# A change to a kernel

A Trainium2 kernel in raw Bass. Each change is traced through the code before it is run; then its result is given, and at the end why.

## The inputs

From the reference program:

~~~python
kernel_name = 'mk_perceiver_d2_seqx_r2_c9a521'
~~~

The reference program's inputs, by name, type and shape:

~~~text
x: float32 [8, 64, 512]
ctx_1024: float32 [8, 512, 512]
mask_BxS2_ik0: int32 [8, 512]
L0_xattn_ln_gamma: float32 [512]
L0_xattn_ln_beta: float32 [512]
L0_xattn_w_q: float32 [512, 1024]
L0_xattn_w_kv: float32 [512, 2048]
L0_xattn_w_out: float32 [1024, 512]
L0_xattn_b_out: float32 [512]
L0_xattn_gate: float32 [1]
L0_attn_Wq: float32 [512, 512]
L0_attn_Wk: float32 [512, 512]
L0_attn_Wv: float32 [512, 512]
L0_attn_Wo: float32 [512, 512]
L0_attn_W_gamma: float32 [16]
L0_attn_b_gamma: float32 [16]
L0_attn_W_lambda: float32 [16]
L0_attn_b_lambda: float32 [16]
L0_ffn_positions: int32 [512]
L0_ffn_theta: float32 [32]
L0_ffn_gamma1: float32 [512]
L0_ffn_gamma2: float32 [512]
L0_ffn_q_w: float32 [512, 1024]
L0_ffn_q_b: float32 [1024]
L0_ffn_k_w: float32 [512, 1024]
L0_ffn_k_b: float32 [1024]
L0_ffn_v_w: float32 [512, 1024]
L0_ffn_v_b: float32 [1024]
L0_ffn_o_w: float32 [1024, 512]
L0_ffn_o_b: float32 [512]
L0_ffn_router_w: float32 [512, 31]
L0_ffn_router_b: float32 [31]
L0_ffn_sh_w1: float32 [512, 512]
L0_ffn_sh_b1: float32 [512]
L0_ffn_sh_w2: float32 [512, 512]
L0_ffn_sh_b2: float32 [512]
L0_ffn_re_w1: float32 [31, 512, 512]
L0_ffn_re_b1: float32 [31, 512]
L0_ffn_re_w2: float32 [31, 512, 512]
L0_ffn_re_b2: float32 [31, 512]
L1_xattn_Wq: float32 [512, 512]
L1_xattn_bq: float32 [512]
L1_xattn_Wk: float32 [512, 512]
L1_xattn_bk: float32 [512]
L1_xattn_Wv: float32 [512, 512]
L1_xattn_bv: float32 [512]
L1_xattn_Wo: float32 [512, 512]
L1_xattn_bo: float32 [512]
L1_attn_Wq: float32 [512, 512]
L1_attn_Wk: float32 [512, 512]
L1_attn_Wv: float32 [512, 512]
L1_attn_Wo: float32 [512, 512]
L1_attn_Wig: float32 [512, 4]
L1_attn_big: float32 [4]
L1_attn_Wfg: float32 [512, 4]
L1_attn_bfg: float32 [4]
L1_attn_norm_w: float32 [4, 128]
L1_attn_Wdown: float32 [512, 512]
L1_ffn_gate_w: float32 [512, 16]
L1_ffn_gate_b: float32 [16]
L1_ffn_w1: float32 [16, 512, 704]
L1_ffn_b1: float32 [16, 704]
L1_ffn_w3: float32 [16, 512, 704]
L1_ffn_b3: float32 [16, 704]
L1_ffn_w2: float32 [16, 704, 512]
L1_ffn_b2: float32 [16, 512]
L1_ffn_sw1: float32 [512, 1408]
L1_ffn_sb1: float32 [1408]
L1_ffn_sw3: float32 [512, 1408]
L1_ffn_sb3: float32 [1408]
L1_ffn_sw2: float32 [1408, 512]
L1_ffn_sb2: float32 [512]
~~~

## The kernel

This version passes the check below. Parts that the changes do not touch are left out, as marked.

~~~python
from contextlib import ExitStack
import concourse.bass as bass
from concourse import mybir
import numpy as np
P = 128
F32 = mybir.dt.float32
F32R = mybir.dt.float32r
I32 = mybir.dt.int32
U32 = mybir.dt.uint32
ALU = mybir.AluOpType
ACT = mybir.ActivationFunctionType
AX_X = mybir.AxisListType.X
NSEQ, SEQ, DIM, CTX = 8, 64, 512, 512
TOK = NSEQ * SEQ
NT = TOK // P
KT = DIM // P
# ... lines 17 to 47 left out
        self.queue, self.emit, self.after = queue, emit, after
# ... lines 49 to 89 left out
            elif s.awaited:
                ins.then_inc(self.sem, 1)
            at += 1
        return at
    def _skip(self, eng, begin, end, seen):
        before, skipped = self.steps[begin].reached, self.steps[end].reached - self.steps[begin].reached
        if skipped:
            if before:
                eng.wait_ge(self.sem, before)
            eng.sem_inc(self.sem, skipped)
        streams = {}
        for s in self.steps[begin:end]:
            if isinstance(s, Transfer) and s.stand_in is None and not s.local:
                streams.setdefault(id(s.stream), []).append(s)
            elif isinstance(s, Transfer) and s.stand_in and self.steps[begin].inner:
                self._wait(eng, s.after, seen)
                s.stand_in(eng).then_inc(s.stream.sem, 16)
        for ts in streams.values():
            if ts[0].count > 16:
                eng.wait_ge(ts[0].stream.sem, ts[0].count - 16)
            eng.sem_inc(ts[0].stream.sem, 16 * len(ts))
class BeginIf(Step):
    inner = False
class EndIf(Step):
    pass
class Stream:
    def __init__(self, sem):
        self.sem, self.total = sem, 0
class Transfer(Step):
    def __init__(self, issuer, stream, emit, after):
        Step.__init__(self, stream, emit, after)
        stream.total += 16
        self.stream, self.count = stream, stream.total
        self.stand_in = None
        self.local = False
def transfer(issuer, stream, emit, *after):
    t = Transfer(issuer, stream, emit, [s for s in after if s is not None])
    for s in t.after:
        s.awaited = True
    issuer.steps.append(t)
    return t
class Ring:
    def __init__(self, buffers):
        self.buffers, self.read, self.n = buffers, [None] * len(buffers), 0
        self.closed = ()
    def take(self, i=None):
        if i is None:
            while self.n % len(self.buffers) in self.closed:
                self.n += 1
            i = self.n % len(self.buffers)
            self.n += 1
        return i, self.buffers[i], self.read[i]
    def free(self, i, step):
        self.read[i] = step
def build_program(nc, A, out_dram):
    ctx = ExitStack()
    def sbuf(name, shape, dt=F32):
        return ctx.enter_context(nc.sbuf_tensor(name, shape, dt))
    x = sbuf("x_tok", [P, NT, DIM])
    xn = sbuf("xn_tok", [P, NT, DIM])
    xnT = sbuf("xnT", [P, KT, TOK])
    cols = sbuf("cols", [P, NCOLS])
    rows = sbuf("rows", [P, NROWS])
    ident = sbuf("ident", [P, P])
    mask_ij = sbuf("mask_ij", [P, P])
    mask_ji = sbuf("mask_ji", [P, P])
    upto = sbuf("upto", [P, P])
    small = sbuf("small", [P, 1024])
    NW = 8
    SPLIT_SLOT = 4
    SPLIT_ARENA = (8 - (NW - SPLIT_SLOT)) * SLOT
    with nc.sbuf_tensor("below_split", [P, SPLIT_SLOT * SLOT], F32):
        with nc.sbuf_tensor("split", [P, 8, KT, DIM], F32R) as split:
            pass
    wmem = sbuf("weights", [P, NW * SLOT])
    wslots = [wmem[:, i * SLOT:(i + 1) * SLOT] for i in range(NW)]
    ARENA = 23424
    EXPERTS_END = ARENA - 4 * DIM - 3 * KT * CTX
    arena = sbuf("arena", [P, ARENA])
    banks = [ctx.enter_context(nc.psum_tensor(f"bank{i}", [P, 512], F32)) for i in range(8)]
    def sem(name):
        return ctx.enter_context(nc.semaphore(name))
    pe, dve, act, pool, sp = (Queue(sem("s_" + n)) for n in ("tensor", "vector", "scalar", "gpsimd", "sync"))
    compute = (pe, dve, act, pool)
    def col(name, j=0, n=1, lo=0, hi=P):
        a = COLS[name][0] + j
        return cols[lo:hi, a:a + n]
    def row(name, j=0, n=None):
        a, w = ROWS[name]
        return rows[:, a + j:a + j + (w if n is None else n)]
    def over_last(ap, n):
        return ap.unsqueeze(2).to_broadcast([ap.shape[0], ap.shape[1], n])
    def over_middle(ap, n):
        return ap.unsqueeze(1).to_broadcast([ap.shape[0], n, ap.shape[1]])
    class Layout:
        def __init__(self, first=0):
            self.at = first
        def __call__(self, *shape):
            n = 1
            for d in shape:
                n *= d
            assert self.at + n <= ARENA, (self.at, n)
            v = arena[:, self.at:self.at + n]
            self.at += n
            if len(shape) == 2:
                v = v.rearrange("p (a b) -> p a b", a=shape[0])
            if len(shape) == 3:
                v = v.rearrange("p (a b c) -> p a b c", a=shape[0], b=shape[1])
            return v
    def stage_end():
        last = [next(s for s in reversed(q.steps) if not isinstance(s, (BeginIf, EndIf))) for q in compute]
        fence.clear()
        fence.extend(last)
        for q in compute:
            q(lambda e: e.nop(), *last)
# ... lines 205 to 232 left out
    wring = Ring(wslots)
    class Weight:
        def __init__(self, name, chunk, slot=None):
            self.i, buf, read = wring.take(slot)
            assert read != "held", name
            self.view = buf.rearrange("p (k n) -> p k n", k=KT)
            src = A[name][chunk]
            self.landed = transfer(sp, wstreams[self.i], lambda e: e.dma_start(buf, src), read)
# ... lines 241 to 329 left out
    class FeatureMajor:
        def __init__(self, src, dst, ring, affine=False):
            self.src, self.dst, self.ring, self.affine = src, dst, ring, affine
            self.banks = [ring.take() for _ in range(KT)]
        def tile(self, i, written):
            for k, (_, bank, free) in enumerate(self.banks):
# ... lines 336 to 338 left out
        def finish(self):
            dst, done = self.dst, []
            for k, (bi, bank, _) in enumerate(self.banks):
# ... lines 342 to 350 left out
                done.append(c)
            return done
    def to_feature_major(src, dst, ring, written, affine=False):
# ... lines 354 to 370 left out
    def multiply_and_normalise(srcT, nk, weights, finish, norm, src, *after):
        written, normed = [], []
        f = FeatureMajor(src, xnT, Ring(banks[4:8]))
        for i, step in multiply(srcT, nk, weights, Ring(banks[0:3]), finish, *after):
# ... lines 375 to 382 left out
    def cross_attention(layer, head_dim, scale, load_weights, q_affine, masked, meanwhile=None):
# ... lines 384 to 386 left out
        L = Layout(SPLIT_ARENA)
        qT = L(tiles, TOK)
        kT1, v1 = L(KT, CTX), L(CTX // P, DIM)
        qblk = [L(P) for _ in range(2)]
        if layer == 1:
            assert L.at <= EXPERTS_END
            L = Layout(EXPERTS_END)
# ... lines 394 to 399 left out
        banks_p, banks_s = Ring(banks[0:3]), Ring(banks[3:5])
        banks_t, banks_o = Ring(banks[5:6]), Ring(banks[6:8])
# ... lines 402 to 416 left out
        def split_weights(part, name, w):
            for k in range(KT):
                a = split_tile(split_k if name == "k" else split_v, w.view, k, w.landed,
                               kv_read.get(part * NSEQ - 1), *entered)
            w.release(a)
            weights_split[name, part] = a
# ... lines 423 to 440 left out
        def kv_groups(c):
            done, part = [], c // NSEQ
            ctx2 = split_ctx[c % 2]
            def key_group(m):
                bi, bank, free = banks_p.take()
                s = multiply_split(bank, lambda a, k: split_k[a][:, k, m * P:(m + 1) * P],
                                   lambda b, k: ctx2[b][:, k, :], free, ctx_split[c], weights_split["k", part])
# ... lines 448 to 453 left out
                done.append(o)
                kv_read[c] = s
            def value_group(t):
                bi, bank, free = banks_p.take()
                s = multiply_split(bank, lambda a, k: ctx2[a][:, k, t * P:(t + 1) * P],
                                   lambda b, k: split_v[b][:, k, :], free, ctx_split[c], weights_split["v", part])
# ... lines 460 to 465 left out
                done.append(o)
                kv_read[c] = s
            kv_ready[c] = done
# ... lines 469 to 471 left out
        def plain_groups(ring):
            done = kv_ready[0] = []
            w_k, w_v = first_weights
            def key_group(m):
# ... lines 476 to 478 left out
                done.append(act(lambda e: e.activation(kT[0][:, m, :], bank[:, :], ACT.Identity, bias=col("bk", m)),
                                s, load_cols))
                ring.free(bi, done[-1])
            def value_group(t):
# ... lines 483 to 485 left out
                done.append(act(lambda e: e.copy(v[0][:, t, :], bank[:, :]), s))
                ring.free(bi, done[-1])
# ... lines 488 to 508 left out
        def attend(w_q, xnT_ready):
            zero = [pool(lambda e, z=z: e.memset(z, 0.0)) for z in qblk]
            q_done, s = [], None
            for m in range(tiles):
                bi, bank, free = banks_p.take()
                w = w_q[m // 4]
                s = project_into(bank[:, :], w, (m % 4) * P, P, lambda k: xnT[:, k, :], free, *xnT_ready)
                if q_affine:
                    c = act(lambda e, m=m, bank=bank: e.activation(qT[:, m, :], bank[:, :], ACT.Identity,
                                                                   bias=col("bq", m)), s, load_cols)
                else:
                    c = act(lambda e, m=m, bank=bank: e.copy(qT[:, m, :], bank[:, :]), s)
# ... lines 521 to 531 left out
            blk_ring, score_ring, prob_ring, probT_ring = Ring(qblk), Ring(scores), Ring(prob), Ring(probT)
            def unit_scores(c, u):
# ... lines 534 to 537 left out
                a = pool(lambda e: e.tensor_copy(blk[r0:r1, 0:SEQ], qT[r0:r1, tile, b * SEQ:(b + 1) * SEQ]),
                         q_done[tile], free, zero[ji])
                a = pool(lambda e: e.tensor_copy(blk[r1:r1 + head_dim, SEQ:P],
                                                 qT[r1:r1 + head_dim, tile, b * SEQ:(b + 1) * SEQ]),
# ... lines 542 to 582 left out
            def unit_values(c, u):
# ... lines 584 to 593 left out
                for h in range(2):
                    lo = r0 + h * head_dim
                    hi = lo + head_dim
                    dst = qT[lo:hi, tile, b * SEQ:(b + 1) * SEQ]
                    src = bank[lo:hi, h * SEQ:(h + 1) * SEQ]
                    if q_affine:
                        o = dve(lambda e, dst=dst, src=src, lo=lo, hi=hi: e.tensor_scalar(
                            dst, src, col("bv", m, 1, lo, hi), None, ALU.add), s, load_cols)
# ... lines 602 to 639 left out
            return qT, last_o
# ... lines 641 to 651 left out
    def self_attention_inputs(weights, feature_major, token_major, ring, xnT_ready):
        done = {}
        for n, dst in feature_major.items():
            w = weights[n]
            for m in range(KT):
                bi, bank, free = ring.take()
                s = project_into(bank[:, :], w, m * P, P, lambda k: xnT[:, k, :], free, *xnT_ready)
                c = act(lambda e, m=m, bank=bank, dst=dst: e.copy(dst[:, m, :], bank[:, :]), s)
                ring.free(bi, c)
                done[n] = c
            w.release(s)
        for n, dst in token_major.items():
            w = weights[n]
            for i in range(NT):
                bi, bank, free = ring.take()
                s = project_tokens(bank[:, :], lambda k, i=i: xnT[:, k, i * P:(i + 1) * P], w, 0, DIM, free,
                                   *xnT_ready)
                c = dve(lambda e, i=i, bank=bank, dst=dst: e.tensor_copy(dst[:, i, :], bank[:, :]), s)
                ring.free(bi, c)
                done[n] = c
            w.release(s)
        return done
# ... lines 674 to 679 left out
    class Experts:
        def __init__(self, layer, n, chosen, hidden_tiles, last_rows, L):
# ... lines 682 to 699 left out
            self.gather_ring = Ring(list(range(4)))
# ... lines 701 to 828 left out
        def run(self, weights, activate, L, first_weights, then=None, meanwhile=None):
# ... lines 830 to 837 left out
            ring_t, ring_up, ring_down = Ring(banks[0:2]), Ring(banks[2:6]), Ring(banks[6:8])
            gather_ring, out_ring, long_ring = self.gather_ring, Ring(list(range(3))), Ring(list(range(3)))
            tok_ring, hid_ring = Ring(self.tokT), Ring(self.hid)
            stage_end()
# ... lines 842 to 853 left out
            def transpose_rows(got, dst, free, gather_ring=gather_ring):
                gi, src, landed = got
                bi, bank, bfree = ring_t.take()
# ... lines 857 to 861 left out
                ring_t.free(bi, c)
                return c
            def up(ex, w_up, tokT, tok_ready, hid, hid_free, width):
                per_bank = 512 // width
                done = []
                for m0 in range(0, ht, per_bank):
# ... lines 868 to 876 left out
                    for m in ms:
                        o, r = (m - m0) * width, self.rows_of[m]
                        done.append(activate(hid[0:r, m, :], m, r, width, [b[0:r, o:o + width] for _, b, _ in got],
                                             [s for _, _, s in got], ex, hid_free))
                    for bi, _, _ in got:
                        ring_up.free(bi, done[-1])
                for w in w_up:
                    w.release(s)
                return done, s
# ... lines 886 to 911 left out
            for ex in range(self.n):
                w_up, w2 = first_weights[ex] if ex < len(first_weights) else weights(ex)
                hi, hid, hfree = hid_ring.take()
                done, s = up(ex, w_up, tokT, tok_ready, hid, hfree, P)
# ... lines 916 to 925 left out
                pend = (ex, 0, hid, 0, done, w2, hi)
# ... lines 927 to 948 left out
            def stored():
                return [t for t in out_ring.read if t is not None]
            first_stored = stored()
            with only_if(self.over[0:1, self.n:self.n + 1], self.over_ready):
# ... lines 953 to 957 left out
                for ex in range(self.n):
                    with only_if(self.over[0:1, ex:ex + 1], inner=True):
# ... lines 960 to 965 left out
                        done, _ = up(ex, w_up, self.tokT_long, tok_ready, self.hid_long, free, 3 * P)
                        for c in range(1, CHUNKS):
                            s = down(ex, c, self.hid_long, (c - 1) * P, done, w2, zeroed)
# ... lines 969 to 971 left out
            if meanwhile:
                meanwhile([next(s for s in reversed(q.steps) if not isinstance(s, (BeginIf, EndIf, Transfer)))
                           for q in (pe, act, dve)], first_stored + stored())
            combine(expert_out[layer], self.first_at, self.first_gate, gather_ring, self.gather_streams,
                        self.gather, then, *first_stored)
            return added
    def layer0_cross_attention():
        small_reset()
        def key_value_weights(part):
            return Weight("L0_xattn_w_kv", part), Weight("L0_xattn_w_kv", 2 + part)
        a = []
        def normalise():
            a.extend(transfer(sp, Stream(sem(f"s_x{i}")), lambda e, i=i: e.dma_start(x[:, i, :], A["x"][:, i, :]))
                     for i in range(NT))
            for slot, src in enumerate((x, xn)):
                scaled = [layer_statistics(i, src, slot, a[i]) for i in range(NT)]
                a[:] = [layer_scale(i, src, xn, slot, scaled[i]) for i in range(NT)]
        attend = cross_attention(0, 64, 64 ** -0.5, key_value_weights, False, False, normalise)
        w_q = [Weight("L0_xattn_w_q", c) for c in range(2)]
        load_late()
        xnT_ready = to_feature_major(xn, xnT, Ring(banks[4:8]), a, affine=True)
        oT, o_ready = attend(w_q, xnT_ready)
        w_out = [Weight("L0_xattn_w_out", c) for c in range(2)]
        tanh_gate = small_buf("tanh_gate", 1)
        tg = act(lambda e: e.activation(tanh_gate[:, :], row("gate"), ACT.Tanh), load_rows[0])
        def finish_gated(i, bank, s):
            a = dve(lambda e: e.tensor_tensor(xn[:, i, :], bank[:, :], row("b_out"), ALU.add), s, load_rows[0])
            return dve(lambda e: e.scalar_tensor_tensor(out=x[:, i, :], in0=xn[:, i, :], scalar=tanh_gate[:, 0:1],
                                                        in1=x[:, i, :], op0=ALU.mult, op1=ALU.add), a, tg)
        ready = multiply_and_normalise(oT, 8, w_out, finish_gated, lambda i, a: layer_norm(i, x, xn, 0, a), xn,
                                       o_ready)
        stage_end()
        return ready
    def layer0_linear_attention(ready):
        x_ready, xn_ready, xnT_ready = ready
        small_reset()
        W = {n: Weight("L0_attn_" + n, 0) for n in ("Wk", "Wq", "Wv", "Wo")}
        ring = Ring(banks)
        L = Layout()
        qT, vT, k_tok, yT = L(KT, TOK), L(KT, TOK), L(NT, DIM), L(KT, TOK)
        ksq = L(NT, DIM)
        done = self_attention_inputs(W, {}, {"Wk": k_tok}, ring, xnT_ready)
        G = NT * HEADS
        g = {n: small_buf("g_" + n, G) for n in ("n2", "rn", "sum", "kbar", "zg", "zl", "log", "one_rho", "L", "minus_L", "tmp")}
        def by_head(buf):
            return buf[:, :, :].rearrange("p i (h d) -> p (i h) d", h=HEADS)
        a = pool(lambda e: e.tensor_tensor(ksq[:, :, :], k_tok[:, :, :], k_tok[:, :, :], ALU.mult), done["Wk"])
        a = dve(lambda e: e.tensor_reduce(g["n2"][:, :], by_head(ksq), AX_X, ALU.add), a)
        a = act(lambda e: e.activation(g["rn"][:, :], g["n2"][:, :], ACT.Sqrt), a)
        a = dve(lambda e: e.tensor_scalar(g["rn"][:, :], g["rn"][:, :], 1e-12, None, ALU.max), a)
# ... lines 1022 to 1028 stand in the diff
            a = dve(lambda e: e.tensor_tensor(d3, s3, over_middle(row(w), NT), ALU.mult), a, load_rows[0])
            return dve(lambda e: e.scalar_tensor_tensor(out=d3, in0=d3, scalar=1.0 / 32, in1=over_middle(row(b), NT),
                                                        op0=ALU.mult, op1=ALU.add), a)
        b = gate_logit(g["zg"], "W_gamma", "b_gamma", a)
        a = gate_logit(g["zl"], "W_lambda", "b_lambda", a)
        a = act(lambda e: e.activation(g["zl"][:, :], g["zl"][:, :], ACT.Exp), a)
        b = act(lambda e: e.activation(g["zg"][:, :], g["zg"][:, :], ACT.Exp, scale=-1.0), b)
        a = dve(lambda e: e.tensor_scalar(g["zl"][:, :], g["zl"][:, :], 1.0, None, ALU.add), a)
        b = dve(lambda e: e.tensor_scalar(g["zg"][:, :], g["zg"][:, :], 1.0, None, ALU.add), b)
        a = dve(lambda e: e.tensor_tensor(g["tmp"][:, :], g["zl"][:, :], g["zg"][:, :], ALU.mult), a, b)
# ... lines 1039 to 1044 stand in the diff
        minus_ready = dve(lambda e, bank=bank: e.tensor_copy(g["minus_L"][:, :], bank[:, 0:G]), s)
        L_ready = dve(lambda e: e.tensor_scalar(g["L"][:, :], g["minus_L"][:, :], -1.0, None, ALU.mult), minus_ready)
        ring.free(bi, minus_ready)
        k_ready = pool(lambda e: e.tensor_tensor(by_head(k_tok), by_head(k_tok), over_last(g["one_rho"], 32), ALU.mult),
                       b, k_ready)
        ring_a, ring_l, ring_y = Ring(banks[0:3]), Ring(banks[3:6]), Ring(banks[6:8])
        decay_ring = Ring([L(KT, P) for _ in range(4)])
        def values(i, r, j, di, dec, ready):
            yi, ybank, yfree = ring_y.take()
            for hm in range(KT):
                h = 4 * hm + j
                s = pe(lambda e, hm=hm, h=h: e.matmul(ybank[r:r + 32, hm * P:(hm + 1) * P],
                                                      k_tok[:, i, 32 * h:32 * h + 32], dec[:, hm, :],
                                                      start=True, stop=True), ready, k_ready, yfree)
            decay_ring.free(di, s)
            y_ready = act(lambda e: e.copy(yT[r:r + 32, :, i * P:(i + 1) * P],
                                           ybank[r:r + 32, :].rearrange("p (a b) -> p a b", a=KT)), s)
            ring_y.free(yi, y_ready)
            return y_ready
        def decayed(i, r, j, di, dec, ex, s2, ai, abank):
            a = dve(lambda e: e.tensor_tensor(dec, abank[:, :].rearrange("p (a b) -> p a b", a=KT), dec, ALU.mult),
                    ex, s2)
            ring_a.free(ai, a)
            return lambda: lambda: values(i, r, j, di, dec, a)
        def scores(i, j):
            r = 32 * j
            li, lbank, lfree = ring_l.take()
            for hm in range(KT):
                c = i * HEADS + 4 * hm + j
                s = broadcast_rows(lbank[:, hm * P:(hm + 1) * P], g["L"][:, c:c + 1], L_ready, lfree)
            ai, abank, afree = ring_a.take()
            for hm in range(KT):
                s2 = pe(lambda e, hm=hm: e.matmul(
                    abank[:, hm * P:(hm + 1) * P], vT[r:r + 32, hm, i * P:(i + 1) * P],
                    qT[r:r + 32, hm, i * P:(i + 1) * P], start=True, stop=True),
                        afree, done["Wq"], done["Wv"])
            di, dec, dfree = decay_ring.take()
            for hm in range(KT):
                c = i * HEADS + 4 * hm + j
                a = dve(lambda e, hm=hm, c=c: e.scalar_tensor_tensor(
                    out=dec[:, hm, :], in0=lbank[:, hm * P:(hm + 1) * P], scalar=g["minus_L"][:, c:c + 1],
                    in1=mask_ji[:, :], op0=ALU.add, op1=ALU.add), s, dfree, masks_ready, minus_ready)
            ring_l.free(li, a)
            ex = act(lambda e: e.activation(dec, dec, ACT.Exp), a)
            return lambda: decayed(i, r, j, di, dec, ex, s2, ai, abank)
        y_ready = pipeline([lambda i=i, j=j: scores(i, j) for i in range(NT) for j in range(4)])
        ready = multiply_and_normalise(yT, 4, [W["Wo"]], finish_plain, lambda i, a: rms_norm(
            i, xn, xn, row("gamma1"), layer_norm(i, x, xn, 0, a)), xn, y_ready)
        stage_end()
        return ready
    def layer0_self_attention(ready):
        x_ready, xn_ready, xnT_ready = ready
        small_reset()
        W = {n: Weight("L0_ffn_" + n, 0) for n in ("q1", "q2", "k1", "k2")}
        W_v = [Weight("L0_ffn_v", c) for c in range(2)]
        W_o = [Weight("L0_ffn_o", c) for c in range(2)]
        L = Layout()
        attn_out = xn
        q1, q2, k1, k2 = (L(KT, TOK) for _ in range(4))
        v_tok = L(NT, 2 * DIM)
        cos, sin, ang = L(SEQ), L(SEQ), L(SEQ)
        rope_ring = Ring([[L(DIM) for _ in range(4)]])
        soft_ring = Ring([L(KT, P) for _ in range(3)])
        probT_ring = Ring([L(KT, P) for _ in range(2)])
# ... lines 1109 to 1121 left out
            a = dve(lambda e: e.tensor_scalar(turns, turns, ROUND, None, ALU.add), a)
            a = dve(lambda e: e.tensor_scalar(turns, turns, -ROUND, None, ALU.add), a)
            src = ang
            for c in (C1, C2, C3):
                a = dve(lambda e, c=c, src=src: e.scalar_tensor_tensor(out=dst, in0=turns, scalar=-c, in1=src,
                                                                       op0=ALU.mult, op1=ALU.add), a)
                src = dst
            if shift:
                a = dve(lambda e: e.tensor_scalar(dst, dst, shift, None, ALU.add), a)
            a = dve(lambda e: e.tensor_scalar(dst, dst, PI, -PI, ALU.min, ALU.max), a)
            return act(lambda e: e.activation(dst, dst, ACT.Sin), a), a
        sin_ready, a = sine(sin, 0.0, ang_done)
        cos_ready, a = sine(cos, PI / 2, a)
        ring = Ring(banks)
        rope_cos, rope_sin = over_middle(cos, NSEQ), over_middle(sin, NSEQ)
        def by_seq(ap):
            return ap.rearrange("p (b s) -> p b s", b=NSEQ)
        for wa, wb, o1, o2, ba, bb in (("q1", "q2", q1, q2, "q_b1", "q_b2"), ("k1", "k2", k1, k2, "k_b1", "k_b2")):
            for m in range(KT):
                ai, abank, free = ring.take()
                s1 = project_into(abank[:, :], W[wa], m * P, P, lambda k: xnT[:, k, :], free, *xnT_ready)
                bi, bbank, free = ring.take()
                s2 = project_into(bbank[:, :], W[wb], m * P, P, lambda k: xnT[:, k, :], free, *xnT_ready)
                W[wa].release(s1)
                W[wb].release(s2)
                ri, (ta, tb, tc, td), rfree = rope_ring.take()
                e1 = act(lambda e, m=m, abank=abank, ta=ta, ba=ba: e.activation(ta, abank[:, :], ACT.Identity,
                                                                                bias=col(ba, m)), s1, rfree, load_cols)
                e2 = act(lambda e, m=m, bbank=bbank, tb=tb, bb=bb: e.activation(tb, bbank[:, :], ACT.Identity,
                                                                                bias=col(bb, m)), s2)
                ring.free(ai, e1)
                ring.free(bi, e2)
                c1 = dve(lambda e, m=m, o1=o1, ta=ta: e.tensor_tensor(by_seq(o1[:, m, :]), by_seq(ta), rope_cos,
                                                                      ALU.mult), e1, cos_ready)
                c2 = pool(lambda e, tb=tb, tc=tc: e.tensor_tensor(by_seq(tc), by_seq(tb), rope_sin, ALU.mult), e2,
                          sin_ready, rfree)
                c3 = dve(lambda e, m=m, o2=o2, ta=ta: e.tensor_tensor(by_seq(o2[:, m, :]), by_seq(ta), rope_sin,
                                                                      ALU.mult), e1, sin_ready)
                c4 = pool(lambda e, tb=tb, td=td: e.tensor_tensor(by_seq(td), by_seq(tb), rope_cos, ALU.mult), e2,
                          cos_ready)
                c5 = dve(lambda e, m=m, o1=o1, tc=tc: e.tensor_tensor(o1[:, m, :], o1[:, m, :], tc, ALU.subtract), c1,
                         c2)
                qk_ready = dve(lambda e, m=m, o2=o2, td=td: e.tensor_tensor(o2[:, m, :], o2[:, m, :], td, ALU.add), c3,
                               c4)
                rope_ring.free(ri, qk_ready)
        for i in range(NT):
            for n in range(2):
                bi, bank, free = ring.take()
                s = project_tokens(bank[:, :], lambda k, i=i: xnT[:, k, i * P:(i + 1) * P], W_v[n], 0, DIM, free,
                                   *xnT_ready)
                v_ready = act(lambda e, i=i, n=n, bank=bank: e.copy(v_tok[:, i, n * DIM:(n + 1) * DIM], bank[:, :]), s)
                ring.free(bi, v_ready)
                W_v[n].release(s)
        stage_end()
        oT = L(8, TOK)
        mx, sm = small_buf("mx", 4, 4), small_buf("sm", 4, 4)
        ring_s, ring_t, ring_o = Ring(banks[0:3]), Ring(banks[3:5]), Ring(banks[5:8])
        mask_q = over_middle(mask_ij[:, :], KT)
        def scores(n, i, j):
            r, u = 32 * j, n % 4
            si, sbank, sfree = ring_s.take()
            for hm in range(KT):
                for half, (qq, kk) in enumerate(((q1, k1), (q2, k2))):
                    s = pe(lambda e, hm=hm, qq=qq, kk=kk, half=half: e.matmul(
                        sbank[:, hm * P:(hm + 1) * P], qq[r:r + 32, hm, i * P:(i + 1) * P],
                        kk[r:r + 32, hm, i * P:(i + 1) * P], start=(half == 0), stop=(half == 1)),
                           sfree, qk_ready)
            pi, pr, pfree = soft_ring.take()
            s3 = sbank[:, :].rearrange("p (a b) -> p a b", a=KT)
            a = dve(lambda e: e.tensor_tensor(pr, s3, mask_q, ALU.add), s, pfree)
            ring_s.free(si, a)
            a = dve(lambda e: e.tensor_reduce(mx[:, u, :], pr, AX_X, ALU.max), a)
            a = dve(lambda e: e.tensor_scalar(mx[:, u, :], mx[:, u, :], -(64 ** -0.5), None, ALU.mult), a)
            for hm in range(KT):
                ex = act(lambda e, hm=hm: e.activation(pr[:, hm, :], pr[:, hm, :], ACT.Exp, bias=mx[:, u, hm:hm + 1],
                                                       scale=64 ** -0.5, accum_out=sm[:, u, hm:hm + 1]), a)
            return lambda: normalised(i, j, u, pi, pr, ex)
        def normalised(i, j, u, pi, pr, ex):
            a = dve(lambda e: e.reciprocal(sm[:, u, :], sm[:, u, :]), ex)
            a = pool(lambda e: e.tensor_tensor(pr, pr, over_last(sm[:, u, :], P), ALU.mult), a)
            return lambda: transposed(i, j, pi, pr, a)
        def transposed(i, j, pi, pr, a):
            ti, tbank, tfree = ring_t.take()
            for hm in range(KT):
                s = pe(lambda e, hm=hm: e.transpose(tbank[:, hm * P:(hm + 1) * P], pr[:, hm, :], ident[:, :]), a,
                       tfree)
            soft_ring.free(pi, s)
            qi, pt, qfree = probT_ring.take()
            c = act(lambda e: e.copy(pt, tbank[:, :].rearrange("p (a b) -> p a b", a=KT)), s, qfree)
            ring_t.free(ti, c)
            return lambda: attended(i, j, qi, pt, c)
        def attended(i, j, qi, pt, c):
            oi, obank, ofree = ring_o.take()
            r = (j % 2) * 64
            for hm in range(KT):
                h = 4 * hm + j
                s = pe(lambda e, hm=hm, h=h: e.matmul(obank[r:r + 64, hm * P:(hm + 1) * P],
                                                      v_tok[:, i, 64 * h:64 * h + 64], pt[:, hm, :],
                                                      start=True, stop=True), c, ofree, v_ready)
            probT_ring.free(qi, s)
            o3 = oT[r:r + 64, j // 2::2, i * P:(i + 1) * P]
            vb = cols[r:r + 64, COLS["v_b"][0] + j // 2:COLS["v_b"][0] + 8:2]
            o = dve(lambda e: e.tensor_tensor(o3, obank[r:r + 64, :].rearrange("p (a b) -> p a b", a=KT),
                                              over_last(vb, P), ALU.add), s)
            ring_o.free(oi, o)
            return o
        o_ready = pipeline([lambda n=n: scores(n, n // 4, n % 4) for n in range(NT * 4)])
        def finish_attention(i, bank, s):
            a = dve(lambda e: e.tensor_tensor(attn_out[:, i, :], bank[:, :], xn[:, i, :], ALU.add), s)
            return dve(lambda e: e.tensor_tensor(attn_out[:, i, :], attn_out[:, i, :], row("o_b"), ALU.add), a)
# ... lines 1232 to 1234 left out
        stage_end()
        return ready
    def layer0_experts(ready):
# ... lines 1238 to 1247 left out
        def key_value_weights(part):
            return Weight("L1_xattn_Wk", part, KV_SLOTS[0]), Weight("L1_xattn_Wv", part, KV_SLOTS[1])
        plain_groups, enter, attend = cross_attention(1, 32, 32 ** -0.5, key_value_weights, True, True)
        L = Layout()
        attn_out, an, anT = xn, L(NT, DIM), xnT
        ring = Ring(banks)
        for i in range(NT):
# ... lines 1255 to 1257 left out
            x_ready = pool(lambda e, i=i: e.tensor_tensor(x[:, i, :], x[:, i, :], row("sh_b2"), ALU.add), a)
        experts = Experts(0, E0, TOP0, HT0, P, L)
        gates_ready = experts.route(router_w, row("router_b"), anT, anT_ready, Ring(banks[7:8]))
# ... lines 1261 to 1263 left out
        up_ring, down_ring = Ring(banks[0:4]), Ring(banks[4:8])
# ... lines 1265 to 1291 left out
        f = FeatureMajor(xn, xnT, Ring(banks[4:8]))
        X = {}
        groups = []
        def second_context(steps, stores):
            groups.extend(enter(steps, stores))
            X["Wq"] = Weight("L1_xattn_Wq", 0)
# ... lines 1298 to 1307 left out
        xnT_ready = f.finish()
        stage_end()
        return X, attend, xnT_ready
    def layer1_cross_attention(ready):
        X, attend, xnT_ready = ready
        small_reset()
        oT, o_ready = attend([X["Wq"]], xnT_ready)
        X["Wo"] = Weight("L1_xattn_Wo", 0)
        def finish_bias(i, bank, s):
            a = dve(lambda e: e.tensor_tensor(xn[:, i, :], bank[:, :], row("bo"), ALU.add), s)
            return dve(lambda e: e.tensor_tensor(x[:, i, :], xn[:, i, :], x[:, i, :], ALU.add), a)
        ready = multiply_and_normalise(oT, 4, [X["Wo"]], finish_bias, lambda i, a: layer_norm(i, x, xn, 0, a), xn,
                                       o_ready)
        stage_end()
        return ready
    def layer1_lstm(ready):
        x_ready, xn_ready, xnT_ready = ready
        small_reset()
        W = {n: Weight("L1_attn_" + n, 0) for n in ("Wq", "Wk", "Wv", "Wo", "Wifg", "Wdown")}
        L = Layout()
        qT, kT, v_tok, o_tok, h_tok = L(4, TOK), L(4, TOK), L(NT, DIM), L(NT, DIM), L(NT, DIM)
        ring = Ring(banks)
        NH, CAP = 4, 15.0
        ifg = small_buf("ifg", NT, 8)
        bi, bank, free = ring.take()
        for i in range(NT):
            s = project_tokens(bank[:, i * 8:(i + 1) * 8], lambda k, i=i: xnT[:, k, i * P:(i + 1) * P], W["Wifg"], 0, 8,
                               free, *xnT_ready)
        W["Wifg"].release(s)
        b3 = bank[:, 0:8 * NT].rearrange("p (i x) -> p i x", i=NT)
        a = dve(lambda e: e.tensor_tensor(ifg, b3, over_middle(row("b_ifg"), NT), ALU.add), s)
        ring.free(bi, a)
        a = act(lambda e: e.activation(ifg, ifg, ACT.Tanh, scale=1.0 / CAP), a)
        ifg_ready = dve(lambda e: e.tensor_scalar(ifg, ifg, CAP, None, ALU.mult), a)
        lsf = small_buf("lsf", NT, NH)
        a = act(lambda e: e.activation(lsf, ifg[:, :, 4:8], ACT.Exp, scale=-1.0), ifg_ready)
        a = dve(lambda e: e.tensor_scalar(lsf, lsf, 1.0, None, ALU.add), a)
        a = act(lambda e: e.activation(lsf, lsf, ACT.Ln), a)
        bi, bank, free = ring.take()
        s = pe(lambda e, bank=bank: e.matmul(bank[:, 0:NT * NH], upto[:, :], lsf.rearrange("p i h -> p (i h)"),
                                             start=True, stop=True), a, free)
        nlf, gj = small_buf("nlf", NT, NH), small_buf("gj", NT, NH)
        nlf_ready = dve(lambda e, bank=bank: e.tensor_copy(nlf.rearrange("p i h -> p (i h)"), bank[:, 0:NT * NH]), s)
        ring.free(bi, nlf_ready)
        gj_ready = dve(lambda e: e.tensor_tensor(gj, ifg[:, :, 0:4], nlf, ALU.add), nlf_ready)
        done = self_attention_inputs(W, {"Wq": qT, "Wk": kT}, {"Wv": v_tok}, ring, xnT_ready)
        gated = []
        for i in range(NT):
            bi, bank, free = ring.take()
            s = project_tokens(bank[:, :], lambda k, i=i: xnT[:, k, i * P:(i + 1) * P], W["Wo"], 0, DIM, free)
            o_done = act(lambda e, i=i, bank=bank: e.activation(o_tok[:, i, :], bank[:, :], ACT.Sigmoid), s)
            ring.free(bi, o_done)
            gated.append(pool(lambda e, i=i: e.tensor_tensor(o_tok[:, i, :], o_tok[:, i, :], row("norm_w"), ALU.mult),
                              o_done, load_rows[0]))
        W["Wo"].release(s)
        stage_end()
        D_ring, C_ring, CT_ring = (Ring([L(NH, P) for _ in range(2)]) for _ in range(3))
        ring_g, ring_s, ring_t, ring_h = Ring(banks[0:2]), Ring(banks[2:4]), Ring(banks[4:6]), Ring(banks[6:8])
        top, gate_top, row_sum, norm = (small_buf(n, NT, NH) for n in ("top", "gate_top", "row_sum", "norm"))
        head_stats = small_buf("head_stats", NT * NH, 6)
        head_mv, head_rstd = small_buf("head_mv", NT * NH, 2), small_buf("head_rstd", NT * NH)
        mask_h = over_middle(mask_ij[:, :], NH)
        def gates_and_scores(i):
            gi, gbank, gfree = ring_g.take()
            for h in range(NH):
                s = broadcast_rows(gbank[:, h * P:(h + 1) * P], gj[:, i, h:h + 1], gj_ready, gfree)
            si, sbank, sfree = ring_s.take()
            for h in range(NH):
                s2 = pe(lambda e, h=h: e.matmul(sbank[:, h * P:(h + 1) * P], qT[:, h, i * P:(i + 1) * P],
                                                kT[:, h, i * P:(i + 1) * P], start=True, stop=True),
                        sfree, done["Wq"], done["Wk"])
            di, D, dfree = D_ring.take()
            g3, s3 = (b[:, :].rearrange("p (a b) -> p a b", a=NH) for b in (gbank, sbank))
            a = dve(lambda e: e.tensor_tensor(D, g3, mask_h, ALU.add), s, dfree)
            ring_g.free(gi, a)
            a = dve(lambda e: e.tensor_reduce(top[:, i, :], D, AX_X, ALU.max), a)
            a = dve(lambda e: e.tensor_scalar(top[:, i, :], top[:, i, :], -1.0, None, ALU.mult), a)
            for h in range(NH):
                d = act(lambda e, h=h: e.activation(D[:, h, :], D[:, h, :], ACT.Exp, bias=top[:, i, h:h + 1]), a)
            a = dve(lambda e: e.tensor_tensor(gate_top[:, i, :], top[:, i, :], nlf[:, i, :], ALU.add), a)
            m = act(lambda e: e.activation(gate_top[:, i, :], gate_top[:, i, :], ACT.Exp), a)
            return lambda: weighted(i, di, D, si, s3, d, m, s2)
        def weighted(i, di, D, si, s3, d, m, s2):
            ci, C, cfree = C_ring.take()
            a = dve(lambda e: e.scalar_tensor_tensor(out=C, in0=s3, scalar=128 ** -0.5, in1=D, op0=ALU.mult,
                                                     op1=ALU.mult), d, s2, cfree)
            c_ready = a
            D_ring.free(di, a)
            ring_s.free(si, a)
            a = dve(lambda e: e.tensor_reduce(row_sum[:, i, :], C, AX_X, ALU.add), a)
            a = dve(lambda e: e.scalar_tensor_tensor(out=norm[:, i, :], in0=row_sum[:, i, :], scalar=-1.0,
                                                     in1=row_sum[:, i, :], op0=ALU.mult, op1=ALU.max), a)
            a = dve(lambda e: e.tensor_tensor(norm[:, i, :], norm[:, i, :], gate_top[:, i, :], ALU.max), a, m)
            a = dve(lambda e: e.tensor_scalar(norm[:, i, :], norm[:, i, :], 1e-6, None, ALU.add), a)
            rn = dve(lambda e: e.reciprocal(norm[:, i, :], norm[:, i, :]), a)
            return lambda: transposed(i, ci, C, c_ready, rn)
        def transposed(i, ci, C, c_ready, rn):
            ti, tbank, tfree = ring_t.take()
            for h in range(NH):
                s = pe(lambda e, h=h: e.transpose(tbank[:, h * P:(h + 1) * P], C[:, h, :], ident[:, :]), c_ready,
                       tfree)
            C_ring.free(ci, s)
            ui, CT, ufree = CT_ring.take()
            c = act(lambda e: e.copy(CT, tbank[:, :].rearrange("p (a b) -> p a b", a=NH)), s, ufree)
            ring_t.free(ti, c)
            return lambda: hidden(i, ui, CT, c, rn)
        def hidden(i, ui, CT, c, rn):
            hi, hbank, hfree = ring_h.take()
            for h in range(NH):
                s = pe(lambda e, h=h: e.matmul(hbank[:, h * P:(h + 1) * P], CT[:, h, :],
                                               v_tok[:, i, h * P:(h + 1) * P], start=True, stop=True), c, hfree,
                       done["Wv"])
# ... lines 1420 to 1423 left out
            ring_h.free(hi, a)
# ... lines 1425 to 1440 left out
        hT_ready = to_feature_major(h_tok, hT, Ring(banks[0:4]), ho_ready)
        ready = multiply_and_normalise(hT, 4, [W["Wdown"]], finish_plain, lambda i, a: layer_norm(i, x, xn, 0, a), xn,
                                       *hT_ready)
        stage_end()
        return ready
    def layer1_experts(ready):
        x_ready, a, xnT_ready = ready
        small_reset()
        gate_w = Weight("gate_w", 0)
        L = Layout()
        ring = Ring(banks)
# ... lines 1452 to 1456 left out
        ring1 = Ring(slots1)
        class Expert1Weight:
            def __init__(self, name, ex):
                self.i, buf, read = ring1.take()
                assert read != "held", name
                if name == "w2":
                    self.view = buf.rearrange("p (k n) -> p k n", k=HT1)
                    full = (HT1 - 1) * DIM
                    transfer(sp, streams1[self.i], lambda e: e.dma_start(buf[:, 0:full], A["L1_w2_full"][ex]), read,
                             *entered)
                    self.landed = transfer(sp, streams1[self.i], lambda e: e.dma_start(
                        buf[0:LAST1, full:full + DIM], A["L1_w2_last"][ex]), read, *entered)
                else:
                    n = KT * INTER1
                    self.view = buf[:, 0:n].rearrange("p (k n) -> p k n", k=KT)
                    self.landed = transfer(sp, streams1[self.i], lambda e: e.dma_start(
                        buf[:, 0:n], A["L1_" + name][ex]), read, *entered)
# ... lines 1474 to 1481 left out
        gates_ready = experts.route(gate_w, row("gate_b"), xnT, xnT_ready, Ring(banks[7:8]))
# ... lines 1483 to 1486 left out
        up_ring, down_ring = Ring(banks[0:4]), Ring(banks[4:8])
# ... lines 1488 to 1490 left out
        hid_ring = Ring([L(TOK) for _ in range(NHID)])
        shared_silu = [L(TOK) for _ in range(3)]
        silu_ring = Ring(shared_silu)
        def hidden_tile(w1, w3, j, b1, b3):
# ... lines 1495 to 1501 left out
            hi, h, hfree = hid_ring.take()
# ... lines 1503 to 1506 left out
            return hi, h, c2, s2
        def down1(parts):
            for i in range(NT):
                bi, bank, free = down_ring.take()
                for n, (hi, h, ready, w2, j) in enumerate(parts):
# ... lines 1512 to 1514 left out
                    if i == NT - 1:
                        hid_ring.free(hi, s)
# ... lines 1517 to 1522 left out
        for gidx in range(3):
# ... lines 1524 to 1528 left out
            for j in range(4 if gidx < 2 else 3):
                t = 4 * gidx + j
                hi, h, ready, s = hidden_tile(w1, w3, j, col("sb1", t), col("sb3", t))
                parts.append((hi, h, ready, w2, j))
# ... lines 1533 to 1545 left out
        L = Layout(mark)
        expert_silu = Ring([L(3 * P) for _ in range(3)])
# ... lines 1548 to 1585 left out
def lay_out(I):
# ... lines 1587 to 1604 left out
    for n in ("Wq", "Wk", "Wv", "Wo"):
# ... lines 1606 to 1663 left out
~~~

## The check

Each version is built for the chip and then run in the instruction-level simulator with its race detector on. The run must end, and the outputs must be finite and agree with the reference within bounds. A version can fail by a data race, a semaphore race, a deadlock, NaN or inf, wrong values, a read of memory that it has not written, or a refusal by the build. The simulator fills memory that was never written with NaN and refuses most reads of bytes that still belong to an earlier tile.

## Change 1, to the kernel above

~~~diff
--- before.py
+++ after.py
@@ -1022,7 +1022,7 @@
         a = dve(lambda e: e.reciprocal(g["rn"][:, :], g["rn"][:, :]), a)
         k_ready = dve(lambda e: e.tensor_tensor(by_head(k_tok), by_head(k_tok), over_last(g["rn"], 32), ALU.mult), a)
         a = dve(lambda e: e.tensor_reduce(g["sum"][:, :], by_head(k_tok), AX_X, ALU.add), k_ready)
-        done = self_attention_inputs(W, {"Wq": qT, "Wv": vT}, {}, ring, xnT_ready)
+        done = self_attention_inputs(W, {"Wq": qT}, {}, ring, xnT_ready)
         def gate_logit(dst, w, b, a):
             d3 = dst[:, :].rearrange("p (i h) -> p i h", i=NT)
             s3 = g["sum"][:, :].rearrange("p (i h) -> p i h", i=NT)
@@ -1039,6 +1039,7 @@
         b = dve(lambda e: e.reciprocal(g["one_rho"][:, :], g["tmp"][:, :]), a)
         b = dve(lambda e: e.tensor_scalar(g["one_rho"][:, :], g["one_rho"][:, :], -1.0, 1.0, ALU.mult, ALU.add), b)
         a = act(lambda e: e.activation(g["log"][:, :], g["tmp"][:, :], ACT.Ln), a)
+        done.update(self_attention_inputs(W, {"Wv": vT}, {}, ring, xnT_ready))
         bi, bank, free = ring.take()
         s = pe(lambda e, bank=bank: e.matmul(bank[:, 0:G], upto[:, :], g["log"][:, :], start=True, stop=True), a, free,
                upto_ready)
~~~

### Trace

1. Inventory of the diff.
 - Hunk 1: the first call of `self_attention_inputs` after `k_ready` now projects only `"Wq": qT`. Its four Wv groups (PE matmuls, ACT copies into `vT`) leave this place.
 - Hunk 2: `done.update(self_attention_inputs(W, {"Wv": vT}, {}, ring, xnT_ready))` comes after the ACT `Ln` into `g["log"]` and before the `ring.take()` of the cumulative-sum matmul. It touches `ring`, PSUM banks, `vT`, the slot of `W["Wv"]` and the key `done["Wv"]`.

2. Bank numbers. `ring = Ring(banks)` has 8 banks. Wk takes 0, 1, 2, 3 (`for i in range(NT)`, NT=4). Wq takes 4, 5, 6, 7 (KT=4). No printed line between the two hunks takes a bank, since `gate_logit` uses only DVE. Wv therefore still takes 0, 1, 2, 3, and the sum matmul still takes bank 4. Numbers do not shift.

3. Are the Wv matmuls safe on their banks? Each carries `free`, the DVE copy of k_tok out of banks 0 to 3, and `*xnT_ready`. Those were emitted earlier, so they are satisfiable. `w.release(s)` still follows the last matmul reading the weight. The release now sits later, but nothing in this stage takes a ninth weight slot. This closes.

4. Is `done["Wv"]` bound before use? `scores` reads `done["Wq"], done["Wv"]` only when `pipeline` runs, after the update. `done["Wk"]` was read for `ksq` before the rebinding. `vT` is written by the ACT copies, and its readers, the `abank` matmuls, wait on `done["Wv"]`, the copy of m=3. Waiting for that later ACT count covers the earlier three copies, given the queue semaphore and the strict FIFO that the Trainium skill's PSUM page gives ScalarE. This closes.

5. Cycle check. PE order: Wq, Wv, sum matmul `s`, scores. ACT order: Wq copies, Sqrt is earlier, the Exps, Ln, Wv copies. The Wv matmuls need nothing from Ln, and `s` waits on Ln, which precedes the Wv copies on ACT. Nothing waits backwards, so no deadlock follows.

6. Who orders the reuse of banks after the ring is replaced? `ring_a, ring_l, ring_y = Ring(banks[0:3]), Ring(banks[3:6]), Ring(banks[6:8])` start with `read = [None] * len(buffers)`, so each first `take()` hands back None. The first writes to each bank depend on their other waits.
 - Banks 0 to 2 (`ring_a`): the matmuls carry `done["Wq"], done["Wv"]`. Ordered after the ACT reads.
 - Banks 6 and 7 (`ring_y`): last read by Wq copies m=2 and 3, before Ln on ACT. `values` comes later and waits on ready values downstream. Ordered.
 - Bank 4: last read by `minus_ready` on DVE. `L_ready` depends on it. Ordered.
 - Bank 5: last read by the Wq copy m=1, before Ln on ACT, and `s` waits on Ln. Ordered.

7. Bank 3 remains. It is the first bank of `ring_l`, so `scores(0, 0)` gets li=0 with lfree=None and issues `broadcast_rows(lbank[:, hm * P:(hm + 1) * P], g["L"][:, c:c + 1], L_ready, lfree)`, before the `abank` matmuls that wait on `done["Wv"]`. Its only printed predecessor is `L_ready`. The last previous reader of bank 3 is the ACT copy of Wv m=3.

8. Does `L_ready` cover that copy? Chain backwards: `L_ready` ← `minus_ready` (DVE) ← `s` (PE) ← `a` (ACT Ln), `free` (Wq copy of bank 4) and `upto_ready`. Before the change, the four Wv copies stood ahead of Ln on ACT, so the Ln count covered them. Now they stand behind it. PE reaching Ln's count says nothing of the m=3 copy.

9. Could another edge cover it? PE executes Wv m=3 and then `s`, which is PE order, not a wait on the ACT copy. DVE waits for `s` only; its earlier waits on ACT are the two Exps and Sqrt. The Pool `k_ready` is not in the chain of `L_ready`. The body of `broadcast_rows` is left out, but its passed dependencies contain no Wv copy. No printed edge exists, so the suspicion stands.

10. The overlap: ACT reads bank 3, all 128 partitions and 512 columns, while PE may write bank 3 columns 0 to 127 onwards. The Trainium skill's PSUM page calls a TensorE write beside a ScalarE read in one bank and quadrant a collision, and asks for a semaphore guard by bank. Even without overlap in time, the pair is unordered, and a late copy would put broadcast L values into `vT[:, 3, :]`.

11. Weighing: no shape, space or operand rule changes, and no cycle was found. The single fault is the write-after-read on bank 3 between the moved ACT copy and the first `broadcast_rows`. The missing order holds on every schedule, whereas wrong values would depend on timing. The forecast is that the race detector reports this first.

Verdict before the run: it fails with a data race (chance of passing: 6 in 100).

### Result

The version failed with a data race.

~~~text
PsumBankConflict: PSUM bank conflict (core 0): PE WRITE(bank3) and the earlier Activation READ(bank3) both use PSUM bank 3, partitions 0-31, and nothing orders them: the earlier instruction is Activation instruction #312 and engine PE is only synchronized with Activation instructions through #308.
Prior Instruction I-19408 : ACT TensorCopy wait:S[s_tensor]>=346 out=[dt.float32@arena_set+3584:[[23424, 128], [1, 512]]] in=[dt.float32@bank3_set:[[512, 128], [1, 512]]]  update:S[s_scalar]++1
Current Instruction I-4715 :  PE Matmult wait:S[s_vector]>=495 out=[dt.float32@bank3_set:[[512, 128], [1, 128]]] in=[dt.float32@ident_set:[[128, 128], [1, 128]], dt.float32@small_set+512:[[1024, 128], [0, 128]]] start_tensor_calc=True stop_tensor_calc=True tile_size=(128, 128) tile_position=(0, 0) 
~~~

## Trying a fix

Steps 7 and 8 found this: PE I-4715 is the first `broadcast_rows` matmul into bank 3, and Activation #312 (I-19408) is the Wv copy of m=3. PE is synchronized only through #308, four copies short. Seeding `ring_l` slot 0 with `done["Wv"]` supplies the wait.

~~~diff
--- before.py
+++ after.py
@@ -1050,4 +1050,5 @@
                        b, k_ready)
         ring_a, ring_l, ring_y = Ring(banks[0:3]), Ring(banks[3:6]), Ring(banks[6:8])
+        ring_l.free(0, done["Wv"])
         decay_ring = Ring([L(KT, P) for _ in range(4)])
         def values(i, r, j, di, dec, ready):
~~~

The first `ring_l.take()` now returns the Wv copy of m=3 as `lfree`, so PE waits for #312 before it writes bank 3. That copy needs only earlier PE matmuls, so no cycle arises. Banks 0 to 2 already wait on `done["Wv"]`, and banks 4 to 7 are ordered through Ln or `minus_ready`. The number of arguments to `broadcast_rows` is unchanged. The remaining risk is a second fault in a left-out part, which seems small. Chance of passing: 94 in 100.

The patched version passed the check.

The run confirms that the wait seeded in `ring_l` clears the bank 3 conflict and that no second fault shows; the patched version was not run on a chip. The fix rests on the left-out body of `broadcast_rows` making its matmul wait for `lfree`, and the pass bears that out. The patch cures the fault and keeps the Wv projection at its new place. It gives up only the overlap of the first broadcast matmuls with the Wv copies, on which the `abank` matmuls waited already. No other printed place needs mending.

## Why change 1 failed

The rule that the simulator applied: two engines' uses of one PSUM bank in the same 32 partitions need an order, whatever each engine's own queue does. Before the change the copies stood ahead of `Ln` on ACT, so every wait that led back to `Ln` covered them too. The Trainium skill's PSUM page makes an overlap in one bank and quadrant a hardware error with wrong data, so a chip would be harmed if the two meet.

The trace in hindsight. The forecast was right. Step 8 decided it, and step 7 found the bank and the None in `lfree`; both hold. The result settles the doubt in step 9, which rested on the left-out body of `broadcast_rows`: that body adds no wait that covers the copy. Step 10's "late copy" with wrong values in `vT[:, 3, :]` was not run.

To carry over. When work on one engine is moved past an instruction whose count others wait for, list the buffers whose reuse that count covered, above all PSUM banks handed to a new `Ring` whose `read` list starts as None.
